# A change to a kernel

A Trainium2 kernel in Tile for eight cores. Each change is traced through the code before it is run; then its result is given, and at the end why.

## The inputs

From the reference program:

~~~python
kernel_name = 'mk_adaln_d1_jaxref_r4_08ee38'
~~~

The reference program's inputs, by name, type and shape, before any split over the cores:

~~~text
L0_attn_x: bfloat16 [4, 1024, 256]
L0_attn_wq: bfloat16 [256, 256]
L0_attn_bq: bfloat16 [256]
L0_attn_wk: bfloat16 [256, 256]
L0_attn_bk: bfloat16 [256]
L0_attn_wv: bfloat16 [256, 256]
L0_attn_bv: bfloat16 [256]
L0_attn_wg: bfloat16 [256, 256]
L0_attn_bg: bfloat16 [256]
L0_attn_wo: bfloat16 [256, 256]
L0_attn_bo: bfloat16 [256]
L0_attn_wd: bfloat16 [16, 256]
L0_attn_bd: bfloat16 [16]
L0_attn_gamma: bfloat16 [256]
L0_attn_beta: bfloat16 [256]
L0_ffn_norm_weight: bfloat16 [256]
L0_ffn_router_w: bfloat16 [8, 256]
L0_ffn_sw1: bfloat16 [256, 1024]
L0_ffn_sb1: bfloat16 [1024]
L0_ffn_sw2: bfloat16 [1024, 256]
L0_ffn_sb2: bfloat16 [256]
L0_ffn_ew1: bfloat16 [8, 256, 1024]
L0_ffn_eb1: bfloat16 [8, 1024]
L0_ffn_ew2: bfloat16 [8, 1024, 256]
L0_ffn_eb2: bfloat16 [8, 256]
L0_c: bfloat16 [4, 256]
L0_wmod: bfloat16 [256, 1536]
~~~

## The kernel

This version passes the check below. Parts that the changes do not touch are left out, as marked.

~~~python
import math
from contextlib import ExitStack, nullcontext
import ml_dtypes
import numpy as np
import concourse.bass as bass
import concourse.tile as tile
from concourse import mybir
from concourse.replica_groups import get_cc_xor_peer_info
from concourse.kernels.custom_comms.mesh import tile_mesh_allgather_device
F32 = mybir.dt.float32
BF = mybir.dt.bfloat16
I32 = mybir.dt.int32
U32 = mybir.dt.uint32
ACTF = mybir.ActivationFunctionType
ALU = mybir.AluOpType
AX = mybir.AxisListType
GROUPS = [list(range(8))]
BATCH = ("core_a", "core_b")
L_MIN = 1e-30
L_MAX = 1e30
ALPHA = 0.95
def input_shard_spec():
    d = {"L0_c": (BATCH, None), "L0_attn_x": (BATCH, None, None)}
    for n in ("wq", "wk", "wv", "wg", "wd"):
        d["L0_attn_" + n] = ("hbm", None)
    for n in ("bq", "bk", "bv", "bg", "bd", "gamma", "beta"):
        d["L0_attn_" + n] = ("hbm",)
    return d
def _tables():
# ... lines 30 to 55 left out
    small2 = np.concatenate([np.tile(np.arange(64.0), (128, 8)), (p[:, None] < p[None, :])], 1).astype(ml_dtypes.bfloat16)
    dlt = (p[:, None] + 128 * np.arange(7)[None, :]).astype(np.float32)
    dpos4 = 4.0 * np.maximum(p[:, None] - p[None, :], 0)
    f32t = np.concatenate(
        [dlt, (128.0 - p)[:, None], kone, np.tile(np.arange(8.0), (128, 1)), dpos4, np.ones((128, 128)) / 16384.0], 1
# ... lines 61 to 64 left out
    def __init__(self, tc, eng):
        self._tc, self._eng, self._last = tc, eng, None
    def __getattr__(self, name):
        fn = getattr(self._eng, name)
        def call(*a, **k):
            if self._last is None:
                self._last = fn(*a, **k)
            else:
                with self._tc.issue_after(self._last.ins):
                    self._last = fn(*a, **k)
            return self._last
        return call
def kernel(tc, ins, outs):
# ... lines 78 to 80 left out
    V, A, G, T = nc.vector, nc.scalar, nc.gpsimd, nc.tensor
# ... lines 82 to 87 left out
    with (
        tc.tile_pool(name="const", bufs=1) as cp,
        tc.tile_pool(name="wts", bufs=1) as wp,
        tc.tile_pool(name="work", bufs=2) as sp,
        tc.tile_pool(name="psS", bufs=2, space=bass.MemoryType.PSUM) as psS,
        tc.tile_pool(name="psO", bufs=2, space=bass.MemoryType.PSUM) as psO,
        tc.tile_pool(name="psG", bufs=2, space=bass.MemoryType.PSUM) as psG,
        ExitStack() as stack,
    ):
        def gen(name, dtype=F32):
            return psG.tile([128, 512 if dtype == F32 else 1024], dtype, name=name, tag="gen")
        def big(name, dtype=F32):
            return psS.tile([128, 1024 if dtype == F32 else 2048], dtype, name=name, tag="S")
        pid = nc.sync.partition_id()
        par = pid & 1
        attn_scope = tc.tile_pool(name="attn", bufs=1)
        ap = attn_scope.__enter__()
        setup = tc.tile_pool(name="setup", bufs=1)
        up = setup.__enter__()
        xf = g_("attn_x")
        xt = up.tile([128, 8, 256], BF, name="xt")
        small = cp.tile([128, small_np.shape[1]], BF, name="small")
        small2 = cp.tile([128, small2_np.shape[1]], BF, name="small2")
        f32t = cp.tile([128, f32_np.shape[1]], F32, name="f32t")
        ropet = ap.tile([128, 2, 1024], BF, name="ropet")
        wl = [up.tile([128, 256], BF, name=f"wl{i}") for i in range(4)]
        wmodA = up.tile([128, 2, 512], BF, name="wmodA")
        wmodB = ap.tile([128, 2, 1024], BF, name="wmodB")
        cT = up.tile([128, 2], BF, name="cT")
        bqk = up.tile([128, 2], BF, name="bqk")
        wdl = up.tile([8, 256], BF, name="wdl")
        brow = ap.tile([128, 2, 128], BF, name="brow")
        bdr = up.tile([128, 8], BF, name="bdr")
        gbr = ap.tile([128, 2, 128], BF, name="gbr")
        def bcast(ap1d, n):
            return ap1d.unsqueeze(0).to_broadcast([n, ap1d.shape[0]])
# ... lines 124 to 145 left out
        xo = cp.tile([128, 4, 256], BF, name="xo")
        nc.sync.dma_start(out=xo[:], in_=xflat[bass.ds(par * 512, 512), :].rearrange("(t p) e -> p t e", p=128))
        wol = cp.tile([128, 2, 2, 128], BF, name="wol")
        wo_v = g_("attn_wo")[:, :].rearrange("(t p) e -> p t e", p=128)
        for gg in range(2):
# ... lines 151 to 153 left out
        rwl = cp.tile([8, 256], BF, name="rwl")
        nc.sync.dma_start(out=rwl[:], in_=g_("ffn_router_w")[:, :])
        b1l = cp.tile([72, 128], BF, name="b1l")
        nc.sync.dma_start(out=b1l[0:64, :], in_=g_("ffn_eb1")[:, :].rearrange("e (j p) -> (e j) p", p=128))
        nc.sync.dma_start(out=b1l[64:72, :], in_=g_("ffn_sb1")[:].rearrange("(j p) -> j p", p=128))
        b2l = cp.tile([9, 256], BF, name="b2l")
        nc.sync.dma_start(out=b2l[0:8, :], in_=g_("ffn_eb2")[:, :])
        nc.sync.dma_start(out=b2l[8:9, :], in_=g_("ffn_sb2")[:].unsqueeze(0))
        nwl = cp.tile([128, 2], BF, name="nwl")
        nc.sync.dma_start(out=nwl[:], in_=g_("ffn_norm_weight")[:].rearrange("(k p) -> p k", p=128))
        nw = cp.tile([128, 2], F32, name="nw")
        bo = cp.tile([128, 256], BF, name="bo")
        nc.sync.dma_start(out=bo[:], in_=bcast(g_("attn_bo")[:], 128))
        w1 = wp.tile([128, 9, 2, 1024], BF, name="w1")
        w2 = wp.tile([128, 9, 8, 256], BF, name="w2")
# ... lines 169 to 173 left out
        ident = small[:, 0:128]
# ... lines 175 to 185 left out
        dummy = cp.tile([128, 512], BF, name="dummy")
        V.memset(dummy[:], 0.5)
        cst = cp.tile([128, 8], F32, name="cst")
        for j, v in enumerate((1e-5, 1e-8, -5.0 * math.log(2.0), 1e-30, 1.0, math.log(ALPHA))):
            V.memset(cst[:, j:j + 1], v)
        EPS5, EPS8, B5LN2, TINY, ONE, LNA = (cst[:, j:j + 1] for j in range(6))
        kTall = ap.tile([128, 8, 1024], BF, name="kTm")
        kTm = [[kTall[:, 4 * g + j, :] for j in range(4)] for g in range(2)]
        qaug = [ap.tile([128, 8, 4, 32], BF, name=f"qaug{g}") for g in range(2)]
        v1 = ap.tile([128, 8, 8, 17], BF, name="v1")
# ... lines 196 to 202 left out
        def rsqrt_act(dst, src, eps, n, scale=1.0, tag="rs"):
            t = sp.tile([128, n], F32, name=tag, tag=tag)
            A.activation(t[:], src, ACTF.Ln, bias=eps, scale=scale)
            A.activation(dst, t[:], ACTF.Exp, scale=-0.5)
        def sigmoid_act(dst, src, n, tag):
            t = sp.tile([128, n], F32, name=tag, tag=tag)
            V.tensor_scalar(t[:], src, -1.0, 40.0, ALU.mult, ALU.min)
            A.activation(t[:], t[:], ACTF.Exp)
            A.activation(t[:], t[:], ACTF.Ln, bias=ONE)
            A.activation(dst, t[:], ACTF.Exp, scale=-1.0)
        WT = [ap.tile([128, 2, 512], BF, name=f"WT{i}") for i in range(2)]
        def make_WT(i):
            for k in range(2):
                pw = gen("pw")
                T.matmul(pw[:], wl[i][:, 128 * k:128 * k + 128], pad, start=True, stop=True)
                A.activation(WT[i][:, k, :], pw[:], ACTF.Copy)
        xh = up.tile([128, 8, 256], BF, name="xh")
        stt = up.tile([128, 8, 6], F32, name="stt")
        mv = up.tile([128, 8, 2], F32, name="mv")
        rstd = up.tile([128, 8], F32, name="rstd")
        hT = ap.tile([128, 2, 1024], BF, name="hT")
        sg = up.tile([128, 2], F32, name="sg")
        def warm(n, pool=None):
            pd_ = psO.tile([128, 512], F32, name="pwarm", tag="og") if pool is None else big("pwarm")
            for _ in range(n):
                T.matmul(pd_[:, 0:512], dummy[:, 0:128], dummy[:], start=True, stop=True)
        warm(11)
        def fill(n, rhs):
            wtile = psO.tile([128, 512], F32, name="pfill", tag="og")
            for _ in range(n):
                T.matmul(wtile[:, 0:256], dummy[:, 0:128], rhs, start=True, stop=True)
        nmr = up.tile([128, 8], F32, name="nmr")
        scT = up.tile([128, 2], BF, name="scT")
        sac = cp.tile([128, 4], F32, name="sac")
        bcol = cp.tile([128, 4, 2], F32, name="bcol")
        scB = ap.tile([128, 2, 128], BF, name="scB")
        QTall = ap.tile([128, 2, 1024], BF, name="QTall")
        QT = [QTall[:, g, :] for g in range(2)]
        QTa = [ap.tile([128, 1024], BF, name=f"QTa{g}") for g in range(2)]
        ksq = [ap.tile([128, 2], F32, name=f"ksq{g}") for g in range(2)]
        def proj_mm(g, i, hf, r, k, pp):
            T.matmul(pp[:], WT[i][:, k, 256 * g + 128 * r:256 * g + 128 * r + 128], hT[:, k, 512 * hf:512 * hf + 512], start=(k == 0), stop=(k == 1))
        def proj_a(g, i, hf, pp):
            t1 = sp.tile([128, 512], BF, name="t1", tag="t1", bufs=3)
            V.scalar_tensor_tensor(t1[:], pp[:], bcol[:, 2 * g, i:i + 1], ropet[:, 0, 512 * hf:512 * hf + 512], ALU.add, ALU.mult)
            return t1
        def proj_b(g, i, hf, pp, t1):
            sl = slice(512 * hf, 512 * hf + 512)
            t2 = sp.tile([128, 512], BF, name="t2", tag="t2", bufs=3)
            V.scalar_tensor_tensor(t2[:], pp[:], bcol[:, 2 * g + 1, i:i + 1], ropet[:, 1, sl], ALU.add, ALU.mult)
            if i == 0:
                V.tensor_tensor(QT[g][:, sl], t1[:], t2[:], ALU.add)
            else:
                k_rows(g, sl, t1, t2)
                junk = sp.tile([128, 512], BF, name="junk", tag="junk", bufs=1)
                V.scalar_tensor_tensor(junk[:], t1[:], 1.0, t1[:], ALU.mult, ALU.mult, accum_out=ksq[g][:, hf:hf + 1])
        def k_rows(g, sl, t1, t2):
            for j in range(4):
                r = slice(32 * j, 32 * j + 32)
                eng = G if j > 0 else V
                eng.tensor_tensor(kTm[g][j][r, sl], t1[r, :], t2[r, :], ALU.add)
        def first_mm(i, hf):
            pb = [big("pp")[:, 0:512], psO.tile([128, 512], F32, name="pp1", tag="og")[:]]
            for r in range(2):
                for k in range(2):
                    T.matmul(pb[r], WT[i][:, k, 128 * r:128 * r + 128], hT[:, k, 512 * hf:512 * hf + 512], start=(k == 0), stop=(k == 1))
            return pb
        def first_t0(i, pb):
            t0 = sp.tile([128, 512], BF, name="t0", tag="t0")
            A.activation(t0[:], pb[0], ACTF.Identity, bias=bcol[:, 0, i:i + 1])
            return t0
        def k_bits(g):
            kb = sp.tile([128, 2, 4], BF, name="kb", tag="kb")
            for hf in range(2):
                V.tensor_scalar(kb[:, hf, :], blk, ksq[g][:, hf:hf + 1], None, ALU.mult)
            return kb
        def first_rope(i, hf, pb, t0, rows=True):
            sl = slice(512 * hf, 512 * hf + 512)
            t1 = sp.tile([128, 512], BF, name="t1", tag="t1", bufs=3)
            t2 = sp.tile([128, 512], BF, name="t2", tag="t2", bufs=3)
            V.scalar_tensor_tensor(t2[:], pb[1], bcol[:, 1, i:i + 1], ropet[:, 1, sl], ALU.add, ALU.mult)
            V.tensor_tensor(t1[:], t0[:], ropet[:, 0, sl], ALU.mult)
            if i == 0:
                V.tensor_tensor(QT[0][:, sl], t1[:], t2[:], ALU.add)
            elif rows:
                k_rows(0, sl, t1, t2)
            return t1, t2
        def first_ksq(hf, t0):
            junk = sp.tile([128, 512], BF, name="junk", tag="junk", bufs=1)
            A.activation(junk[:], t0[:], ACTF.Square, accum_out=ksq[0][:, hf:hf + 1])
        pn2s = [None, None]
        def q_norm_mm(g, q2, kb):
            pn2 = gen("pn2")
            for t in range(8):
                T.matmul(pn2[:, 4 * t:4 * t + 4], q2[:, 128 * t:128 * t + 128], blk, start=(t == 0), stop=True, skip_group_check=True)
            for hf in range(2):
                T.matmul(pn2[:, 32:36], ones_bf, kb[:, hf, :], start=False, stop=(hf == 1), skip_group_check=True)
            return pn2
        def q_norm_fin(g, pn2):
            k2 = sp.tile([128, 4], F32, name="k2", tag="k2")
            V.tensor_copy(k2[:], pn2[:, 32:36])
            pr = sp.tile([128, 8, 4], F32, name="pr", tag="pr")
            V.tensor_tensor(pr[:], pn2[:, 0:32].rearrange("p (t j) -> p t j", j=4), k2[:].unsqueeze(1).to_broadcast([128, 8, 4]), ALU.mult)
            A.activation(pr[:], pr[:], ACTF.Ln, bias=TINY, scale=1.0 / 1024.0)
            A.activation(qaug[g][:, :, :, 16], pr[:], ACTF.Exp, scale=0.5, bias=LNA)
        def q_square(g):
            q2 = sp.tile([128, 1024], BF, name="q2", tag="q2", bufs=1)
            V.tensor_tensor(q2[:], QT[g], QT[g], ALU.mult)
            return q2, k_bits(g)
        def q_shift(g):
            qa = qaug[g]
            pq = gen("pq", BF)
            for t in range(8):
                T.transpose(pq[:, 128 * t:128 * t + 128], qa[:, t, :, :].rearrange("p j c -> p (j c)"), ident)
            for hf in range(2):
                sl = slice(512 * hf, 512 * hf + 512)
                V.tensor_tensor(QTa[g][:, sl], QT[g][:, sl], pq[:, sl], ALU.add)
        hm = up.tile([128, 2], F32, name="hm")
        hmb = up.tile([128, 2, 128], BF, name="hmb")
        z = up.tile([128, 8], F32, name="z")
        pd = up.tile([128, 8], F32, name="pd")
        ld = ap.tile([128, 8], F32, name="ld")
        WvgT = ap.tile([128, 2, 256], BF, name="WvgT")
        wdT = up.tile([128, 2, 8], BF, name="wdT")
        Dh = ap.tile([128, 8, 128], BF, name="Dh")
        def decay_diag(h):
            (V if h == 0 else G).tensor_scalar(Dh[:, h, :], dpos4, ld[:, h:h + 1], None, ALU.mult)
        facl = up.tile([128, 8, 8], F32, name="facl")
        fac = ap.tile([128, 8, 8], F32, name="fac")
        Dq = fac[:, 7, :]
        ld4 = ap.tile([128, 8], F32, name="ld4")
        Vd = ap.tile([128, 28, 8, 17], BF, name="Vd")
        dbase = [0, 7, 13, 18, 22, 25, 27]
        def v_decay(g, d):
            n = 7 - d
            V.tensor_tensor(
                Vd[:, dbase[d]:dbase[d] + n, 4 * g:4 * g + 4, :],
                v1[:, d + 1:8, 4 * g:4 * g + 4, :],
                fac[:, d, 4 * g:4 * g + 4].unsqueeze(2).unsqueeze(1).to_broadcast([128, n, 4, 17]),
                ALU.mult,
            )
        last_mm = [None]
        def scores_of(kx, qx, dx, kt):
            ps = big("ps")
            tail = None
            for hf in range(2):
                diag = kt // 4 == hf
                tail = T.matmul(ps[:, 512 * hf:512 * hf + 512], kx[:, 128 * kt:128 * kt + 128], qx[:, 512 * hf:512 * hf + 512], start=True, stop=not diag, skip_group_check=True)
                if diag:
                    tail = T.matmul(ps[:, 128 * kt:128 * kt + 128], ident, dx, start=False, stop=True, skip_group_check=True)
            last_mm[0] = tail
            return ps
        def scores(h, kt):
            g, j = h // 4, h % 4
            return scores_of(kTm[g][j], QTa[g][:], Dh[:, h, :], kt)
        def aggr(t):
            V.bn_aggr(mv[:, t, :], stt[:, t, :])
        def x_hat(t):
            if t == 1:
                A.activation(xh[:, t, :], xt[:, t, :], ACTF.Identity, scale=rstd[:, t:t + 1], bias=nmr[:, t:t + 1])
            else:
                V.tensor_scalar(xh[:, t, :], xt[:, t, :], mv[:, t, 0:1], rstd[:, t:t + 1], ALU.subtract, ALU.mult)
        def w_mm(i):
            pws = [gen("pw"), gen("pw")]
            for k in range(2):
                T.matmul(pws[k][:], wl[i][:, 128 * k:128 * k + 128], pad, start=True, stop=True)
            return pws
        def w_out(i, k, pws):
            A.activation(WT[i][:, k, :], pws[k][:], ACTF.Copy)
        def flip(hf):
            px = [big("pxa", BF), psO.tile([128, 1024], BF, name="pxb", tag="og")]
            for t in range(4):
                for k in range(2):
                    T.transpose(px[k][:, 128 * t:128 * t + 128], xh[:, 4 * hf + t, 128 * k:128 * k + 128], ident)
            return px
        def h_in(hf, px, k):
            dst, src = hT[:, k, 512 * hf:512 * hf + 512], px[k][:, 0:512]
            if k == 0:
                A.activation(dst, src, ACTF.Identity, scale=sac[:, 2 + k:3 + k], bias=sac[:, k:k + 1])
            else:
                V.tensor_scalar(dst, src, sac[:, 2 + k:3 + k], sac[:, k:k + 1], ALU.mult, ALU.add)
        def v_mm(hf):
            pvv = gen("pvv") if hf == 0 else psO.tile([128, 512], F32, name="pvv1", tag="og")
            T.matmul(pvv[:].rearrange("p (t n) -> p t n", t=4), ones_bf[0:1, :], brow[0:1, 0, :].unsqueeze(1).to_broadcast([1, 4, 128]), start=True, stop=False, skip_group_check=True)
            for t4 in range(4):
                for k in range(2):
                    T.matmul(pvv[:, 128 * t4:128 * t4 + 128], hT[:, k, 512 * hf + 128 * t4:512 * hf + 128 * t4 + 128], WvgT[:, k, 0:128], start=False, stop=(k == 1), skip_group_check=True)
            return pvv
        def v_out(hf, pvv):
            dst, src = v1[:, 4 * hf:4 * hf + 4, :, 0:16], pvv[:].rearrange("p (t h c) -> p t h c", t=4, c=16)
            if hf == 0:
                A.activation(dst, src, ACTF.Copy)
            else:
                V.tensor_copy(dst, src)
        V, A, T = _InOrder(tc, nc.vector), _InOrder(tc, nc.scalar), _InOrder(tc, nc.tensor)
# ... lines 398 to 416 left out
        for ch in range(4):
# ... lines 418 to 464 left out
        q2s = sp.tile([128, 1024], BF, name="q2", tag="q2", bufs=1)
# ... lines 466 to 474 left out
        sgz = sp.tile([128, 8], F32, name="sgz", tag="sgz")
# ... lines 476 to 493 left out
        decay_diag(0)
        V.tensor_tensor(facl[:, 0:7, :], ld[:].unsqueeze(1).to_broadcast([128, 7, 8]), dlt.unsqueeze(2).to_broadcast([128, 7, 8]), ALU.mult)
        V.tensor_scalar(facl[:, 7, :], ld[:], d128, None, ALU.mult)
        V.tensor_scalar(ld4[:], ld[:], 4.0, None, ALU.mult)
# ... lines 498 to 503 left out
        V, A, T = nc.vector, nc.scalar, nc.tensor
        decay_diag(1)
        bc = cp.tile([128, 1024], F32, name="bc")
        gabo = cp.tile([128, 256], F32, name="gabo")
        def mod_rows(ch):
            pr = gen("pmr")
            for k in range(2):
                T.matmul(pr[:], scB[:, k, :], wmodB[:, k, 512 * ch:512 * ch + 512], start=(k == 0), stop=(k == 1))
            V.tensor_copy(bc[:, 512 * ch:512 * ch + 512], pr[:])
        def mod_floor():
            G.tensor_scalar(bc[:, 512:768], bc[:, 512:768], 1.0, None, ALU.add)
            for c0 in (0, 768):
                sgn = sp.tile([128, 256], F32, name="sgn", tag="sgn", bufs=1)
                v = bc[:, c0:c0 + 256]
                G.tensor_scalar(sgn[:], v, 0.0, 2.0, ALU.is_ge, ALU.mult)
                G.tensor_scalar(sgn[:], sgn[:], -1.0, None, ALU.add)
                G.tensor_tensor(v, v, sgn[:], ALU.mult)
                G.tensor_scalar(v, v, 0.25, None, ALU.max)
                G.tensor_tensor(v, v, sgn[:], ALU.mult)
            G.tensor_tensor(gabo[:], bc[:, 0:256], bo[:], ALU.mult)
            G.tensor_tensor(b2l[:], b2l[:], bc[0:9, 768:1024], ALU.mult)
            for q in range(2):
                G.tensor_tensor(w2[:, 8, 4 * q:4 * q + 4, :], w2[:, 8, 4 * q:4 * q + 4, :], bc[:, 768:1024].unsqueeze(1).to_broadcast([128, 4, 256]), ALU.mult)
        setup.__exit__(None, None, None)
        ptp = stack.enter_context(tc.tile_pool(name="pt", bufs=3, reuse_waits="tile"))
        slp = ptp
        krow = ptp.tile([128, 1024], F32, name="krow", bufs=1)
        nc.sync.dma_start(out=krow[:], in_=krow_d[:, :])
        gt = ap.tile([128, 8, 128], BF, name="gt")
        gz = ap.tile([128, 8, 128], BF, name="gz")
        ge = ap.tile([128, 8, 128], F32, name="ge")
        def g_half(hf):
            pg = gen("pgt")
            for t4 in range(4):
                for k in range(2):
                    T.matmul(pg[:, 128 * t4:128 * t4 + 128], hT[:, k, 512 * hf + 128 * t4:512 * hf + 128 * t4 + 128], WvgT[:, k, 128:256], start=(k == 0), stop=(k == 1), skip_group_check=True)
            V.tensor_tensor(gz[:, 4 * hf:4 * hf + 4, :], pg[:].rearrange("p (t c) -> p t c", t=4), brow[:, 1, :].unsqueeze(1).to_broadcast([128, 4, 128]), ALU.add)
            e = ge[:, 4 * hf:4 * hf + 4, :]
            V.tensor_scalar(e, gz[:, 4 * hf:4 * hf + 4, :], -1.0, 40.0, ALU.mult, ALU.min)
        def g_exp():
            A.activation(ge[:], ge[:], ACTF.Exp)
        def g_add():
            V.tensor_scalar(ge[:], ge[:], 1.0, None, ALU.add)
        def g_rec(t):
            V.reciprocal(ge[:, t, :], ge[:, t, :])
        gb = ap.tile([128, 8, 128], BF, name="gb")
        def g_mul():
            V.tensor_tensor(gz[:], gz[:], ge[:], ALU.mult)
        def g_mul2():
            V.tensor_tensor(gt[:], gz[:], gbr[:, 0, :].unsqueeze(1).to_broadcast([128, 8, 128]), ALU.mult)
            V.tensor_tensor(gb[:], gz[:], gbr[:, 1, :].unsqueeze(1).to_broadcast([128, 8, 128]), ALU.mult)
        woT = cp.tile([128, 2, 256], BF, name="woT")
        rwT = cp.tile([128, 2, 8], BF, name="rwT")
        b1c = cp.tile([128, 72], F32, name="b1c")
        xb = cp.tile([128, 4, 256], F32, name="xb")
        def consts_a():
            pwo = gen("pwo", BF)
            for gg in range(2):
                for mo in range(2):
                    T.transpose(pwo[:, 256 * gg + 128 * mo:256 * gg + 128 * mo + 128], wol[:, mo, gg, :], ident)
                T.transpose(pwo[:, 512 + 8 * gg:520 + 8 * gg], rwl[:, 128 * gg:128 * gg + 128], ident[0:8, 0:8])
            for gg in range(2):
                V.tensor_tensor(woT[:, gg, :], pwo[:, 256 * gg:256 * gg + 256], bc[:, 0:256], ALU.mult)
            V.tensor_copy(rwT[:].rearrange("p k n -> p (k n)"), pwo[:, 512:528])
        def consts_b():
            pb1 = gen("pb1", BF)
            T.transpose(pb1[:, 0:72], b1l[:], ident[0:72, 0:72])
            V.tensor_copy(b1c[:], pb1[:, 0:72])
            V.tensor_copy(nw[:], nwl[:])
            for t in range(4):
                G.tensor_tensor(xb[:, t, :], xo[:, t, :], gabo[:], ALU.add)
        pay = ap.tile([128, 8, 128], BF, name="pay")
        rcv = cp.tile([128, 2, 4, 128], BF, name="rcv")
        lG = ap.tile([128, 8, 8], F32, name="lG")
        lS = ap.tile([128, 8], F32, name="lS")
        def expo(ps):
            P = ptp.tile([128, 1024], BF, name="P", tag="P")
            A.activation(P[:], ps[:], ACTF.Exp, scale=0.25)
            return P
        def new_og():
            return psO.tile([128, 2, 8, 17], F32, name="og", tag="og")
        def weigh_of(vpast, vfut, kt, P, og):
            for qt in range(8):
                rhs, f = (vpast(qt), 0) if qt >= kt else (vfut(qt), 1)
                T.matmul(og[:, f, qt, :], P[:, 128 * qt:128 * qt + 128], rhs, start=(kt == 0 and qt == 0), stop=(kt == 7), skip_group_check=True)
        def weigh(h, kt, P, og):
            weigh_of(lambda q: v1[:, kt, h, :], lambda q: Vd[:, dbase[kt - q - 1] + q, h, :], kt, P, og)
        def finish_a(og, Dcol, l_out):
            o = sp.tile([128, 8, 17], F32, name="o", tag="o")
            V.tensor_copy(o[:], og[:, 0, :, :])
            V.scalar_tensor_tensor(o[:, 0:7, :], og[:, 1, 0:7, :], Dcol, o[:, 0:7, :], ALU.mult, ALU.add)
            V.tensor_scalar(l_out, o[:, :, 16], 1e-36, None, ALU.max)
            rl = sp.tile([128, 8], F32, name="rl", tag="rl")
            V.reciprocal(rl[:], l_out)
            on = sp.tile([128, 8, 16], F32, name="on", tag="on", bufs=6)
            sq = sp.tile([128, 8, 16], F32, name="sq", tag="sq")
            s2 = sp.tile([128, 2], F32, name="s2", tag="s2", bufs=3)
            V.scalar_tensor_tensor(on[:], o[:, :, 0:16], 1.0, rl[:].unsqueeze(2).to_broadcast([128, 8, 16]), ALU.mult, ALU.mult, accum_out=s2[:, 0:1])
            V.scalar_tensor_tensor(sq[:], on[:], 1.0, on[:], ALU.mult, ALU.mult, accum_out=s2[:, 1:2])
            return on, s2
        def finish_s(on, s2):
            pg = gen("pg")
            T.matmul(pg[:, 0:2], onesN, s2[:], start=True, stop=True)
            mg = sp.tile([128, 2], F32, name="mg", tag="mg", bufs=6)
            V.tensor_copy(mg[:], pg[:, 0:2])
            vr = sp.tile([128, 1], F32, name="vr", tag="vr", bufs=6)
            V.scalar_tensor_tensor(vr[:], mg[:, 0:1], mg[:, 0:1], mg[:, 1:2], ALU.mult, ALU.subtract)
            V.tensor_scalar(vr[:], vr[:], 0.0, -1.0, ALU.min, ALU.mult)
            return on, mg, vr
        def finish_b(cols, on, mg, vr):
            rg = sp.tile([128, 1], F32, name="rg", tag="rg")
            rsqrt_act(rg[:], vr[:], EPS5, 1, tag="rs2")
            V.scalar_tensor_tensor(on[:], on[:], mg[:, 0:1], gt[:, :, cols], ALU.subtract, ALU.mult)
            V.scalar_tensor_tensor(pay[:, :, cols], on[:], rg[:, 0:1], gb[:, :, cols], ALU.mult, ALU.add)
        def head_cols(h):
            return slice(16 * h, 16 * h + 16)
        def guard():
            lf = lG[:].rearrange("p j t -> p (j t)")
            ok = sp.tile([128, 64], F32, name="ok", tag="ok", bufs=1)
            okc = sp.tile([128, 1], F32, name="okc", tag="okc", bufs=1)
            V.tensor_scalar(ok[:], lf, L_MIN, None, ALU.is_ge)
            V.scalar_tensor_tensor(ok[:], lf, L_MAX, ok[:], ALU.is_le, ALU.mult, accum_out=okc[:])
            badb = sp.tile([128, 1], BF, name="badb", tag="badb", bufs=1)
            V.tensor_scalar(badb[:], okc[:], -1.0, 64.0, ALU.mult, ALU.add)
            pf = gen("pf")
            T.matmul(pf[0:1, 0:1], badb[:], ones_bf[:, 0:1], start=True, stop=True)
            fl = sp.tile([1, 1], I32, name="fl", tag="fl")
            V.tensor_copy(fl[:], pf[0:1, 0:1])
            return fl
        def redo(fl):
            fv = nc.values_load(fl[0:1, 0:1], min_val=0, max_val=8192)
            with tc.If(fv > 0):
                with tc.For_i(0, 8) as hv:
                    kc = slp.tile([128, 1024], BF, name="kc", tag="kc", bufs=1)
                    V.tensor_copy(kc[:], kTall[:, bass.ds(hv, 1), :].rearrange("p o n -> p (o n)"))
                    qc = slp.tile([128, 1024], BF, name="qc", tag="qc", bufs=1)
                    V.tensor_copy(qc[:], QTall[:, bass.ds(hv // 4, 1), :].rearrange("p o n -> p (o n)"))
                    sc1 = sp.tile([128, 2], F32, name="sc1", tag="sc1", bufs=1)
                    V.tensor_copy(sc1[:, 0:1], ld4[:, bass.ds(hv, 1)])
                    V.tensor_copy(sc1[:, 1:2], fac[:, 7, bass.ds(hv, 1)])
                    dc = slp.tile([128, 128], BF, name="dc", tag="dc", bufs=1)
                    V.tensor_copy(dc[:], Dh[:, bass.ds(hv, 1), :].rearrange("p o n -> p (o n)"))
                    vc = slp.tile([128, 8, 17], BF, name="vc", tag="vc", bufs=1)
                    V.tensor_copy(vc[:], v1[:, :, bass.ds(hv, 1), :].rearrange("p t o c -> p t (o c)"))
                    vdc = slp.tile([128, 28, 17], BF, name="vdc", tag="vdc", bufs=1)
                    V.tensor_copy(vdc[:], Vd[:, :, bass.ds(hv, 1), :].rearrange("p t o c -> p t (o c)"))
                    dmx = sp.tile([128, 8], F32, name="dmx", tag="dmx", bufs=1)
                    for qt in range(8):
                        ps = big("ps")
                        for hf in range(2):
                            T.matmul(ps[:, 512 * hf:512 * hf + 512], qc[:, 128 * qt:128 * qt + 128], kc[:, 512 * hf:512 * hf + 512], start=True, stop=True)
                        sc = ge[:].rearrange("p t c -> p (t c)")
                        V.tensor_scalar(sc, krow[:], -128.0 * qt, 0.0, ALU.add, ALU.max)
                        V.scalar_tensor_tensor(sc, sc, sc1[:, 0:1], ps[:], ALU.mult, ALU.add)
                        V.tensor_reduce(dmx[:, qt:qt + 1], sc, AX.X, ALU.max)
                    qa = qaug[0]
                    V.tensor_copy(qa[:, :, :, 16], dmx[:].unsqueeze(2).to_broadcast([128, 8, 4]))
                    pq = gen("pq", BF)
                    for t in range(8):
                        T.transpose(pq[:, 128 * t:128 * t + 128], qa[:, t, :, :].rearrange("p j c -> p (j c)"), ident)
                    qs = slp.tile([128, 1024], BF, name="qs", tag="qs", bufs=1)
                    V.tensor_tensor(qs[:], qc[:], pq[:], ALU.add)
                    og = gen("ogs")[:, 0:272].rearrange("p (f t c) -> p f t c", f=2, c=17)
                    for kt in range(8):
                        P = expo(scores_of(kc[:], qs[:], dc[:], kt))
                        weigh_of(lambda q: vc[:, kt, :], lambda q: vdc[:, dbase[kt - q - 1] + q, :], kt, P, og)
                    finish_b(bass.ds(hv * 16, 16), *finish_s(*finish_a(og, sc1[:, 1:2], lS[:])))
        def exchange():
            with tc.collective(replica_groups=GROUPS, shared_outs=[rcv[:]], sems=1, alternate_barrier_sems=True) as cc:
                (recv,) = cc.sems
                for arm in tc.SwitchCoreId([mybir.EngineType.Pool], n=128):
                    p = arm.logical % 2
                    peer = get_cc_xor_peer_info(arm.logical, 1, node_id_4=arm.node_id_4)
                    cc.remote_dma(rcv[:, 1], pay[:, 4 - 4 * p:8 - 4 * p, :], remote_sem=recv, pid=peer.peer_pid, routing_id=peer.peer_routing_id, dma_engine_mask=peer.peer_dma_mask)
                    cc.remote_dma(rcv[:, 0], pay[:, 4 * p:4 * p + 4, :], remote_sem=recv, pid=arm.pa.pnc, routing_id=arm.pa.rid, dma_engine_mask=peer.peer_dma_mask)
                cc.wait_inc(recv, 32, acquire=[rcv[:]])
        vd = [lambda d=d: v_decay(1, d) for d in range(7)]
        box = {}
        def pj(i, hf):
            def unit(r, k):
                if k == 0:
                    box["pp"] = gen("pp0")
                proj_mm(1, i, hf, r, k, box["pp"])
                if k == 1:
                    if r == 0:
                        box["t1"] = proj_a(1, i, hf, box["pp"])
                    else:
                        proj_b(1, i, hf, box["pp"], box["t1"])
            return [lambda r=r, k=k: unit(r, k) for r in range(2) for k in range(2)]
        def q_sq():
            box["q"] = q_square(1)
        def q_mm():
            q_norm_fin(1, q_norm_mm(1, *box["q"]))
        idle = lambda: None
        def decay_some(lo, hi):
            for h in range(lo, hi):
                decay_diag(h)
        def g_rec2(t):
            g_rec(t)
            g_rec(t + 1)
        bg = [lambda: decay_some(2, 4)]
        heads = [f for i, hf in ((1, 0), (1, 1), (0, 0), (0, 1)) for f in pj(i, hf)]
        for k, f in enumerate(heads):
            bg.append(f)
            if k % 4 == 3:
                bg.append(vd[k // 4])
        bg.append(lambda: (vd[4](), vd[5]()))
        bg += [q_sq, q_mm, vd[6], lambda: q_shift(1)]
        bg += [lambda: decay_some(4, 8), lambda: mod_rows(0), lambda: mod_rows(1), mod_floor, lambda: g_half(0), idle, lambda: g_half(1), g_exp, g_add]
        bg += [lambda t=t: g_rec2(t) for t in range(0, 8, 2)]
        bg += [g_mul, consts_a, idle, g_mul2, consts_b, idle, idle]
        its = [(h, kt) for h in range(8) for kt in range(8)]
        og, fin = None, None
        late = []
        for n, (h, kt) in enumerate(its):
            P = expo(sq_.pop(0))
            if n + 2 < len(its):
                sq_.append(scores(*its[n + 2]))
            if kt == 0:
                og = new_og()
            weigh(h, kt, P, og)
            if kt == 1 and fin is not None:
                mid = finish_a(fin[1], Dq[:, fin[0]:fin[0] + 1], lG[:, fin[0], :])
            elif bg:
                with tc.issue_after(last_mm[0].ins) if n + 2 < len(its) else nullcontext():
                    bg.pop(0)()
            elif late and kt != 0:
                finish_b(*late.pop(0))
            if kt == 3 and fin is not None:
                late.append((head_cols(fin[0]), *finish_s(*mid)))
            if kt == 7:
                fin = (h, og)
        while late:
            finish_b(*late.pop(0))
        r = finish_s(*finish_a(fin[1], Dq[:, 7:8], lG[:, 7, :]))
        fl = guard()
        finish_b(head_cols(7), *r)
# ... lines 741 to 746 left out
        fp = stack.enter_context(tc.tile_pool(name="ffn", bufs=2, reuse_waits="tile"))
        x2 = fp.tile([128, 4, 256], F32, name="x2", bufs=1)
        comb = cp.tile([128, 4, 9], F32, name="comb")
        over = cp.tile([128, 4, 8], F32, name="over")
        V.memset(comb[:, :, 8:9], 1.0)
        gbB = bc[:, 768:1024]
        HC = [dict(), dict()]
        def og1(name, dtype=F32):
            return psO.tile([128, 512 if dtype == F32 else 1024], dtype, name=name, tag="og")
        def pre_a(c):
            pt = gen("pt", BF)
            aT = fp.tile([128, 2, 2, 128], BF, name="aT", tag="aT")
            for tt in range(2):
                for gg in range(2):
                    T.transpose(pt[:, 256 * tt + 128 * gg:256 * tt + 128 * gg + 128], rcv[:, gg, 2 * c + tt, :], ident)
            A.activation(aT[:].rearrange("p t k n -> p (t k n)"), pt[:, 0:512], ACTF.Copy)
            po = og1("po")
            for tt in range(2):
                for gg in range(2):
                    T.matmul(po[:, 256 * tt:256 * tt + 256], aT[:, tt, gg, :], woT[:, gg, :], start=(gg == 0), stop=(gg == 1), skip_group_check=True)
            V.tensor_tensor(x2[:, 2 * c:2 * c + 2, :], po[:].rearrange("p (t n) -> p t n", t=2), xb[:, 2 * c:2 * c + 2, :], ALU.add)
        def pre_b(c):
            D = HC[c]
            mv2 = sp.tile([128, 2, 2], F32, name="mv2", tag="mv2")
            for tt in range(2):
                s6 = sp.tile([128, 6], F32, name="s6", tag="s6")
                V.bn_stats(s6[:], x2[:, 2 * c + tt, :])
                V.bn_aggr(mv2[:, tt, :], s6[:])
            r2 = sp.tile([128, 2], F32, name="r2", tag="r2")
            rsqrt_act(r2[:], mv2[:, :, 1], EPS5, 2, tag="rs3")
            h2 = fp.tile([128, 2, 256], F32, name="h2", tag="h2")
            hs = fp.tile([128, 256], F32, name="hs", tag="hs")
            ss = sp.tile([128, 2], F32, name="ss", tag="ss")
# ... lines 780 to 784 left out
            r3 = sp.tile([128, 2], F32, name="r3", tag="r3")
            rsqrt_act(r3[:], ss[:], EPS8, 2, scale=1.0 / 256.0, tag="rs4")
            nb = fp.tile([128, 2, 256], BF, name="nb", tag="nb")
# ... lines 788 to 792 left out
            nT = fp.tile([128, 2, 256], BF, name="nT", tag="nT")
# ... lines 794 to 797 left out
        def logits(c):
            if not pl_box:
                pl_box.append(og1("pl"))
            nT = HC[c]["nT"]
            for tt in range(2):
                t = 2 * c + tt
                for k in range(2):
                    T.matmul(pl_box[0][:, 8 * t:8 * t + 8], nT[:, k, 128 * tt:128 * tt + 128], rwT[:, k, :], start=(t == 0 and k == 0), stop=(k == 1), skip_group_check=True)
        S = fp.tile([128, 4, 8, 64], BF, name="S", bufs=1)
        combb = fp.tile([128, 4, 9], BF, name="combb", bufs=1)
        def route():
            pr = sp.tile([128, 4, 8], F32, name="prb", tag="prb")
            sigmoid_act(pr[:].rearrange("p t e -> p (t e)"), pl_box[0][:, 0:32], 32, "sgr")
            v8 = sp.tile([128, 4, 8], F32, name="v8", tag="v8")
            ix = sp.tile([128, 4, 8], U32, name="ix", tag="ix")
# ... lines 813 to 816 left out
            ixf = sp.tile([128, 4, 2], F32, name="ixf", tag="ixf")
            V.tensor_copy(ixf[:], ix[:, :, 0:2])
            io = iota8.unsqueeze(1).to_broadcast([128, 4, 8])
            eq = sp.tile([128, 2, 4, 8], F32, name="eq", tag="eq")
            for s in range(2):
                V.tensor_tensor(eq[:, s], io, ixf[:, :, s:s + 1].to_broadcast([128, 4, 8]), ALU.is_equal)
            sel = sp.tile([128, 4, 8], BF, name="sel", tag="sel")
# ... lines 824 to 827 left out
            posm = sp.tile([128, 4, 8], F32, name="posm", tag="posm")
# ... lines 829 to 832 left out
            den = sp.tile([128, 4, 1], F32, name="den", tag="den")
            V.scalar_tensor_tensor(den[:], v8[:, :, 0:1], 1e-6, v8[:, :, 1:2], ALU.add, ALU.add)
            V.reciprocal(den[:], den[:])
            w12 = sp.tile([128, 4, 2], F32, name="w12", tag="w12")
# ... lines 837 to 842 left out
        xg = fp.tile([128, 2, 8, 256], BF, name="xg", bufs=1)
# ... lines 844 to 857 left out
        CT = fp.tile([128, 2, 8, 128], BF, name="CT", bufs=1)
        wsl = fp.tile([128, 2, 8], F32, name="wsl", bufs=1)
        cbT = fp.tile([9, 512], BF, name="cbT", bufs=1)
# ... lines 861 to 882 left out
        def relu(dst, src, b, on_act):
            if on_act:
                A.activation(dst, src, ACTF.Relu, bias=b)
            else:
                V.tensor_scalar(dst, src, b, 0.0, ALU.add, ALU.max)
        def hidden(w1e, b1e, rhs, act=(0, 2, 4, 5, 6)):
            hh = fp.tile([128, 8, 256], BF, name="hh", tag="hh", bufs=4)
            for q in range(2):
                ph = big("ph")
                for j4 in range(4):
                    jj = q * 4 + j4
                    for k in range(2):
                        T.matmul(ph[:, 256 * j4:256 * j4 + 256], w1e[:, k, 128 * jj:128 * jj + 128], rhs(k), start=(k == 0), stop=(k == 1), skip_group_check=True)
                for j4 in range(4):
                    relu(hh[:, q * 4 + j4, :], ph[:, 256 * j4:256 * j4 + 256], b1e[:, q * 4 + j4:q * 4 + j4 + 1], q * 4 + j4 in act)
            return hh
        acc = []
        def shared(c):
            hh = hidden(w1[:, 8, :, :], b1c[:, 64:72], lambda k: HC[c]["nT"][:, k, :], (0, 1, 2, 4, 5, 6) if c == 0 else tuple(range(8)))
            if c == 0:
                acc.extend(gen(f"acc{tt}")[:].rearrange("p (c n) -> p c n", c=2) for tt in range(2))
            for tt in range(2):
                for jj in range(8):
                    T.matmul(acc[tt][:, c, :], hh[:, jj, 128 * tt:128 * tt + 128], w2[:, 8, jj, :], start=(c == 0 and jj == 0), stop=False, skip_group_check=True)
        def bias2():
            for c in range(2):
                for tt in range(2):
                    T.matmul(acc[tt][:, c, :], cbT[:, 256 * c + 128 * tt:256 * c + 128 * tt + 128], b2l[:], start=False, stop=False, skip_group_check=True)
        def hid_e(e):
            return hidden(w1[:, e, :, :], b1c[:, 8 * e:8 * e + 8], lambda k: xg[:, k, e, :])
        def out_half(e, hg, c, py, y, last):
            for jj in range(8):
                T.matmul(py[:, 256 * c:256 * c + 256], hg[:, jj, 128 * c:128 * c + 128], w2[:, e, jj, :], start=(jj == 0 and (c == 0 or last)), stop=(jj == 7), skip_group_check=True)
            V.scalar_tensor_tensor(y[:, c, :], py[:, 256 * c:256 * c + 256], wsl[:, c, e:e + 1], gbB, ALU.mult, ALU.mult)
        def new_y():
            return fp.tile([128, 2, 256], BF, name="y", tag="y", bufs=4)
        def out_e(e, hg):
            py = og1("py")
            y = new_y()
            for c in range(2):
                for jj in range(8):
                    T.matmul(py[:, 256 * c:256 * c + 256], hg[:, jj, 128 * c:128 * c + 128], w2[:, e, jj, :], start=(c == 0 and jj == 0), stop=(jj == 7), skip_group_check=True)
            for c in range(2):
                V.scalar_tensor_tensor(y[:, c, :], py[:, 256 * c:256 * c + 256], wsl[:, c, e:e + 1], gbB, ALU.mult, ALU.mult)
            return y
        def combine_half(e, y, c):
            for tt in range(2):
                r = slice(64 * tt, 64 * tt + 64)
                T.matmul(acc[tt][:, c, :], CT[r, c, e, :], y[r, c, :], start=False, stop=(e == 7), skip_group_check=True)
        def combine(e, y):
            for c in range(2):
                combine_half(e, y, c)
        def overflow_flag():
            ov = sp.tile([128, 1], F32, name="ov", tag="ov")
            ob2 = sp.tile([128, 32], F32, name="ob2", tag="ob2")
            V.tensor_scalar(ob2[:], over[:].rearrange("p t e -> p (t e)"), 0.0, None, ALU.is_gt)
            V.tensor_reduce(ov[:], ob2[:], AX.X, ALU.add)
            ovb = sp.tile([128, 1], BF, name="ovb", tag="ovb")
            V.tensor_copy(ovb[:], ov[:])
            pf = og1("pf2")
            T.matmul(pf[0:1, 0:1], ovb[:], ones_bf[:, 0:1], start=True, stop=True)
            f2 = sp.tile([1, 1], I32, name="f2", tag="f2")
            V.tensor_copy(f2[:], pf[0:1, 0:1])
            return f2
        def overflow(f2):
            fv2 = nc.values_load(f2[0:1, 0:1], min_val=0, max_val=4096)
            with tc.If(fv2 > 0):
                with tc.For_i(0, 8) as ev_:
                    b1x = sp.tile([128, 8], F32, name="b1x", tag="b1x", bufs=1)
                    ovx = sp.tile([128, 4], F32, name="ovx", tag="ovx", bufs=1)
                    V.tensor_copy(b1x[:], b1c[:, bass.ds(ev_ * 8, 8)])
                    V.tensor_copy(ovx[:], over[:, :, bass.ds(ev_, 1)].rearrange("p t o -> p (t o)"))
                    for c in range(2):
                        hh = hidden(w1[:, bass.ds(ev_, 1), :, :].rearrange("p o k n -> p (o k) n"), b1x[:], lambda k: HC[c]["nT"][:, k, :])
                        w2e = w2[:, bass.ds(ev_, 1), :, :].rearrange("p o k n -> p (o k) n")
                        for tt in range(2):
# ... lines 959 to 961 left out
                            tmp = fp.tile([128, 256], F32, name="hs", tag="hs")
# ... lines 963 to 965 left out
        evs = [fp.tile([128, 8, 512], BF, name=f"ev{c}", bufs=1) for c in range(2)]
        for c in range(2):
            G.memset(evs[c][:], 0.0)
        def send_half(cc, c):
            ob = fp.tile([128, 2, 256], BF, name="ob", tag="ob")
# ... lines 971 to 1028 left out
~~~

## The check

Each version is built for the chip and then run in the instruction-level simulator with its race detector on. The run must end, and the outputs must be finite and agree with the reference within bounds. A version can fail by a data race, a semaphore race, a deadlock, NaN or inf, wrong values, a read of memory that it has not written, or a refusal by the build. The simulator fills memory that was never written with NaN and refuses most reads of bytes that still belong to an earlier tile. Tile gives a tile its slot at its first write; tiles of one tag take their slots in the order in which the code first writes them, while other ready work may be reordered; a deadlock over slots is found when the kernel is built. The race detector takes semaphore waits and drains, with what follows from them, as order. Queue order serves between TensorE's matmuls and transposes, except in the row-tile case below; on another engine it does not order a compute instruction's write after an earlier compute instruction's read, whatever the distance. It also counts as data races, when nothing orders them, two engines on one PSUM bank and 32-partition quadrant, reads included; two matmuls from different row tiles of one tiling mode into one bank and quadrant; and two Pool instructions in which different Q7 cores both read or both write the same 16 partitions, the cores being counted from each operand's start partition. A wait on an engine's compute instruction covers its earlier compute instructions. Most reads of SBUF or PSUM bytes last written under another tensor's name are refused, padding included.

## Change 1, to the kernel above

~~~diff
--- before.py
+++ after.py
@@ -505,11 +505,13 @@
         decay_diag(1)
         bc = cp.tile([128, 1024], F32, name="bc")
         gabo = cp.tile([128, 256], F32, name="gabo")
-        def mod_rows(ch):
-            pr = gen("pmr")
-            for k in range(2):
-                T.matmul(pr[:], scB[:, k, :], wmodB[:, k, 512 * ch:512 * ch + 512], start=(k == 0), stop=(k == 1))
-            V.tensor_copy(bc[:, 512 * ch:512 * ch + 512], pr[:])
+        parts = {}
+        def mod_rows(ch, k):
+            if k == 0:
+                parts["m"] = gen("pmr")
+            T.matmul(parts["m"][:], scB[:, k, :], wmodB[:, k, 512 * ch:512 * ch + 512], start=(k == 0), stop=(k == 1))
+            if k == 1:
+                V.tensor_copy(bc[:, 512 * ch:512 * ch + 512], parts["m"][:])
         def mod_floor():
             G.tensor_scalar(bc[:, 512:768], bc[:, 512:768], 1.0, None, ALU.add)
             for c0 in (0, 768):
@@ -532,14 +534,16 @@
         gt = ap.tile([128, 8, 128], BF, name="gt")
         gz = ap.tile([128, 8, 128], BF, name="gz")
         ge = ap.tile([128, 8, 128], F32, name="ge")
-        def g_half(hf):
-            pg = gen("pgt")
-            for t4 in range(4):
+        def g_half(hf, q):
+            if q == 0:
+                parts["g"] = gen("pgt")
+            pg = parts["g"]
+            for t4 in (2 * q, 2 * q + 1):
                 for k in range(2):
                     T.matmul(pg[:, 128 * t4:128 * t4 + 128], hT[:, k, 512 * hf + 128 * t4:512 * hf + 128 * t4 + 128], WvgT[:, k, 128:256], start=(k == 0), stop=(k == 1), skip_group_check=True)
-            V.tensor_tensor(gz[:, 4 * hf:4 * hf + 4, :], pg[:].rearrange("p (t c) -> p t c", t=4), brow[:, 1, :].unsqueeze(1).to_broadcast([128, 4, 128]), ALU.add)
-            e = ge[:, 4 * hf:4 * hf + 4, :]
-            V.tensor_scalar(e, gz[:, 4 * hf:4 * hf + 4, :], -1.0, 40.0, ALU.mult, ALU.min)
+            if q == 1:
+                V.tensor_tensor(gz[:, 4 * hf:4 * hf + 4, :], pg[:].rearrange("p (t c) -> p t c", t=4), brow[:, 1, :].unsqueeze(1).to_broadcast([128, 4, 128]), ALU.add)
+                V.tensor_scalar(ge[:, 4 * hf:4 * hf + 4, :], gz[:, 4 * hf:4 * hf + 4, :], -1.0, 40.0, ALU.mult, ALU.min)
         def g_exp():
             A.activation(ge[:], ge[:], ACTF.Exp)
         def g_add():
@@ -556,15 +560,18 @@
         rwT = cp.tile([128, 2, 8], BF, name="rwT")
         b1c = cp.tile([128, 72], F32, name="b1c")
         xb = cp.tile([128, 4, 256], F32, name="xb")
-        def consts_a():
-            pwo = gen("pwo", BF)
-            for gg in range(2):
+        def consts_a(gg):
+            if gg == 0:
+                parts["w"] = gen("pwo", BF)
+            pwo = parts["w"]
+            if gg < 2:
                 for mo in range(2):
                     T.transpose(pwo[:, 256 * gg + 128 * mo:256 * gg + 128 * mo + 128], wol[:, mo, gg, :], ident)
-                T.transpose(pwo[:, 512 + 8 * gg:520 + 8 * gg], rwl[:, 128 * gg:128 * gg + 128], ident[0:8, 0:8])
-            for gg in range(2):
                 V.tensor_tensor(woT[:, gg, :], pwo[:, 256 * gg:256 * gg + 256], bc[:, 0:256], ALU.mult)
-            V.tensor_copy(rwT[:].rearrange("p k n -> p (k n)"), pwo[:, 512:528])
+            else:
+                for k in range(2):
+                    T.transpose(pwo[:, 512 + 8 * k:520 + 8 * k], rwl[:, 128 * k:128 * k + 128], ident[0:8, 0:8])
+                V.tensor_copy(rwT[:].rearrange("p k n -> p (k n)"), pwo[:, 512:528])
         def consts_b():
             pb1 = gen("pb1", BF)
             T.transpose(pb1[:, 0:72], b1l[:], ident[0:72, 0:72])
@@ -576,6 +583,8 @@
         rcv = cp.tile([128, 2, 4, 128], BF, name="rcv")
         lG = ap.tile([128, 8, 8], F32, name="lG")
         lS = ap.tile([128, 8], F32, name="lS")
+        vrA = ap.tile([128, 8], F32, name="vrA")
+        rgA = ap.tile([128, 8], F32, name="rgA")
         def expo(ps):
             P = ptp.tile([128, 1024], BF, name="P", tag="P")
             A.activation(P[:], ps[:], ACTF.Exp, scale=0.25)
@@ -595,26 +604,25 @@
             V.tensor_scalar(l_out, o[:, :, 16], 1e-36, None, ALU.max)
             rl = sp.tile([128, 8], F32, name="rl", tag="rl")
             V.reciprocal(rl[:], l_out)
-            on = sp.tile([128, 8, 16], F32, name="on", tag="on", bufs=6)
+            on = sp.tile([128, 8, 16], F32, name="on", tag="on", bufs=7)
             sq = sp.tile([128, 8, 16], F32, name="sq", tag="sq")
             s2 = sp.tile([128, 2], F32, name="s2", tag="s2", bufs=3)
             V.scalar_tensor_tensor(on[:], o[:, :, 0:16], 1.0, rl[:].unsqueeze(2).to_broadcast([128, 8, 16]), ALU.mult, ALU.mult, accum_out=s2[:, 0:1])
             V.scalar_tensor_tensor(sq[:], on[:], 1.0, on[:], ALU.mult, ALU.mult, accum_out=s2[:, 1:2])
             return on, s2
-        def finish_s(on, s2):
+        def finish_s(on, s2, vr):
             pg = gen("pg")
             T.matmul(pg[:, 0:2], onesN, s2[:], start=True, stop=True)
-            mg = sp.tile([128, 2], F32, name="mg", tag="mg", bufs=6)
+            mg = sp.tile([128, 2], F32, name="mg", tag="mg", bufs=7)
             V.tensor_copy(mg[:], pg[:, 0:2])
-            vr = sp.tile([128, 1], F32, name="vr", tag="vr", bufs=6)
-            V.scalar_tensor_tensor(vr[:], mg[:, 0:1], mg[:, 0:1], mg[:, 1:2], ALU.mult, ALU.subtract)
-            V.tensor_scalar(vr[:], vr[:], 0.0, -1.0, ALU.min, ALU.mult)
-            return on, mg, vr
-        def finish_b(cols, on, mg, vr):
-            rg = sp.tile([128, 1], F32, name="rg", tag="rg")
-            rsqrt_act(rg[:], vr[:], EPS5, 1, tag="rs2")
+            V.scalar_tensor_tensor(vr, mg[:, 0:1], mg[:, 0:1], mg[:, 1:2], ALU.mult, ALU.subtract)
+            V.tensor_scalar(vr, vr, 0.0, -1.0, ALU.min, ALU.mult)
+            return on, mg
+        def finish_r(rg, vr, n):
+            rsqrt_act(rg, vr, EPS5, n, tag=f"rs2_{n}")
+        def finish_b(cols, rg, on, mg):
             V.scalar_tensor_tensor(on[:], on[:], mg[:, 0:1], gt[:, :, cols], ALU.subtract, ALU.mult)
-            V.scalar_tensor_tensor(pay[:, :, cols], on[:], rg[:, 0:1], gb[:, :, cols], ALU.mult, ALU.add)
+            V.scalar_tensor_tensor(pay[:, :, cols], on[:], rg, gb[:, :, cols], ALU.mult, ALU.add)
         def head_cols(h):
             return slice(16 * h, 16 * h + 16)
         def guard():
@@ -667,7 +675,10 @@
                     for kt in range(8):
                         P = expo(scores_of(kc[:], qs[:], dc[:], kt))
                         weigh_of(lambda q: vc[:, kt, :], lambda q: vdc[:, dbase[kt - q - 1] + q, :], kt, P, og)
-                    finish_b(bass.ds(hv * 16, 16), *finish_s(*finish_a(og, sc1[:, 1:2], lS[:])))
+                    vr1 = sp.tile([128, 2], F32, name="vr1", tag="vr1", bufs=1)
+                    on, mg = finish_s(*finish_a(og, sc1[:, 1:2], lS[:]), vr1[:, 0:1])
+                    finish_r(vr1[:, 1:2], vr1[:, 0:1], 1)
+                    finish_b(bass.ds(hv * 16, 16), vr1[:, 1:2], on, mg)
         def exchange():
             with tc.collective(replica_groups=GROUPS, shared_outs=[rcv[:]], sems=1, alternate_barrier_sems=True) as cc:
                 (recv,) = cc.sems
@@ -709,12 +720,15 @@
                 bg.append(vd[k // 4])
         bg.append(lambda: (vd[4](), vd[5]()))
         bg += [q_sq, q_mm, vd[6], lambda: q_shift(1)]
-        bg += [lambda: decay_some(4, 8), lambda: mod_rows(0), lambda: mod_rows(1), mod_floor, lambda: g_half(0), idle, lambda: g_half(1), g_exp, g_add]
-        bg += [lambda t=t: g_rec2(t) for t in range(0, 8, 2)]
-        bg += [g_mul, consts_a, idle, g_mul2, consts_b, idle, idle]
+        bg += [lambda: (decay_some(4, 8), g_half(0, 0)), lambda: g_half(0, 1), lambda: g_half(1, 0), lambda: g_half(1, 1)]
+        bg += [lambda: mod_rows(0, 0), lambda: (g_exp(), mod_rows(0, 1)), g_add, lambda: (g_rec2(0), mod_rows(1, 0)), lambda: mod_rows(1, 1)]
+        bg += [lambda: (mod_floor(), g_rec2(2)), lambda: g_rec2(4), lambda: g_rec2(6), g_mul, lambda: consts_a(0), lambda: consts_a(1), g_mul2, lambda: consts_a(2), consts_b]
         its = [(h, kt) for h in range(8) for kt in range(8)]
         og, fin = None, None
         late = []
+        def fin_b():
+            h, on, mg = late.pop(0)
+            finish_b(head_cols(h), rgA[:, h:h + 1], on, mg)
         for n, (h, kt) in enumerate(its):
             P = expo(sq_.pop(0))
             if n + 2 < len(its):
@@ -727,17 +741,23 @@
             elif bg:
                 with tc.issue_after(last_mm[0].ins) if n + 2 < len(its) else nullcontext():
                     bg.pop(0)()
-            elif late and kt != 0:
-                finish_b(*late.pop(0))
+            elif late and n >= 48:
+                if n == 48:
+                    finish_r(rgA[:, 0:5], vrA[:, 0:5], 5)
+                elif n == 60:
+                    finish_r(rgA[:, 5:7], vrA[:, 5:7], 2)
+                elif late[0][0] < 5 or n > 60:
+                    fin_b()
             if kt == 3 and fin is not None:
-                late.append((head_cols(fin[0]), *finish_s(*mid)))
+                late.append((fin[0], *finish_s(*mid, vrA[:, fin[0]:fin[0] + 1])))
             if kt == 7:
                 fin = (h, og)
         while late:
-            finish_b(*late.pop(0))
-        r = finish_s(*finish_a(fin[1], Dq[:, 7:8], lG[:, 7, :]))
+            fin_b()
+        on, mg = finish_s(*finish_a(fin[1], Dq[:, 7:8], lG[:, 7, :]), vrA[:, 7:8])
         fl = guard()
-        finish_b(head_cols(7), *r)
+        finish_r(rgA[:, 7:8], vrA[:, 7:8], 1)
+        finish_b(head_cols(7), rgA[:, 7:8], on, mg)
         warm(14, big)
         redo(fl)
         exchange()
~~~

### Trace

1. The hunks in order.
 - `mod_rows(ch, k)`: split in two calls, with PSUM tile `pmr` (tag `gen`, 2 slots) held in `parts["m"]`; writes `bc`.
 - `g_half(hf, q)`: split in two, `pgt` (tag `gen`) held in `parts["g"]`; writes `gz`, `ge`.
 - `consts_a(gg)`: split in three, `pwo` (tag `gen`) held in `parts["w"]`; writes `woT`, `rwT`.
 - New tiles `vrA`, `rgA`, [128, 8] F32 in pool `attn`.
 - `finish_a`, `finish_s`, `finish_r`, `finish_b`: `on` and `mg` get 7 buffers; variance goes to a passed column, and the reciprocal root to `rg` through `finish_r`, tag `rs2_{n}`.
 - `redo`: new tile `vr1` [128, 2] for one head.
 - `bg` list: new order and length; the `idle` entries go.
 - Main loop: `finish_r` at `n == 48` (columns 0:5) and `n == 60` (5:7); `fin_b` elsewhere from 48 on.
 - Tail: `finish_r` for column 7, then `finish_b`.

2. `mod_rows` split. Does the open accumulation survive other work on tag `gen`? The k=0 matmul starts the bank and k=1 adds to the same tile. A `pg` from `finish_s` between the calls would take the other of two slots, in another bank, so its `start=True` clears nothing of `pmr`. The PSUM page of the Trainium skill limits the clearing to the bank containing the output. The copy to `bc` follows k=1 and Tile supplies the wait.

3. `g_half` split. For q=0, `t4` is 0 and 1; for q=1, 2 and 3. Each group runs k=0, k=1 consecutively before the next group's `start` clears bits, so no partial sum is overwritten. The `tensor_tensor` reading all of `pg` runs at q=1, after all four blocks. `gz` and `ge` halves 0 and 1 are both written before `g_exp` in the list.

4. `consts_a` split. At gg=0 the transposes fill columns 0 to 255, gg=1 256 to 511, gg=2 512 to 527. VectorE reads block 0 while TensorE may next write block 1 of the same bank: is that a bank conflict? Both accesses belong to one tile, and Tile serializes a same-bank pair of two engines within a tensor. Transposes overwrite, so cleared bits lose nothing. `bc[:, 0:256]` is scaled after `mod_floor` in the list, as before. Each `pwo` column read has been written.

5. `finish_s` and `finish_a`. `vr` is now an AP such as `vrA[:, h:h+1]`, and the two V instructions write it, in place the second time. Operands are F32 SBUF on VectorE, legal. Heads 0 to 6 can each hold one `on` and one `mg`; 7 buffers cover that. Head 7's `on` is written after the `while late` loop in trace order, when slots have been released.

6. `redo`. `vr1[:, 0:1]` is written by `finish_s`, read by `finish_r`, which writes `vr1[:, 1:2]`; then `finish_b` reads it. Complete in each trip. The `pr` of the `gen` tag is not involved.

7. `bg` length. Entries:
 - `decay_some(2, 4)`: 1.
 - `heads`: 4 calls of `pj`, each 4 units, 16; plus `vd[k // 4]` at k = 3, 7, 11, 15, 4. Running total 21.
 - `(vd[4](), vd[5]())`: 22.
 - `q_sq, q_mm, vd[6], q_shift(1)`: 26.
 - `(decay_some(4, 8), g_half(0, 0))`, `g_half(0, 1)`, `g_half(1, 0)`, `g_half(1, 1)`: 30.
 - `mod_rows(0, 0)`, `(g_exp(), mod_rows(0, 1))`, `g_add`, `(g_rec2(0), mod_rows(1, 0))`, `mod_rows(1, 1)`: 35.
 - `(mod_floor(), g_rec2(2))`, `g_rec2(4)`, `g_rec2(6)`, `g_mul`, `consts_a(0)`, `consts_a(1)`, `g_mul2`, `consts_a(2)`, `consts_b`: 44.

8. Where each entry runs. The branch `if kt == 1 and fin is not None` takes the iteration away from `elif bg`. At n=1 `fin` is still None, so `bg` is popped. `fin` is set at n=7. From there the lost iterations are n = 9, 17, 25, 33, 41, 49, 57. Numbering entries from 0:
 - n = 0 to 8: entries 0 to 8.
 - n = 10 to 16: entries 9 to 15.
 - n = 18 to 24: entries 16 to 22.
 - n = 26 to 32: entries 23 to 29.
 - n = 34 to 40: entries 30 to 36.
 - n = 42 to 48: entries 37 to 43.

 The iterations 0 to 47 offer 48 − 5 = 43 pops. Entry 43, the 44th, is `consts_b`, and it is popped at n = 48.

9. Does `finish_r(rgA[:, 0:5], vrA[:, 0:5], 5)` still run? It stands under `elif late and n >= 48:` with `if n == 48:`. At n = 48 (h=6, kt=0) the earlier arm `elif bg:` is true, since one entry remains, so the third arm is not entered. The value n = 48 does not recur, and no other printed line writes columns 0 to 4 of `rgA`: the remaining writers are `rgA[:, 5:7]` at n = 60 and `rgA[:, 7:8]` after the loop.

10. The readers. At n = 49 kt is 1, so `finish_a` for head 5 runs. At n = 50 `bg` is empty and `late` holds heads 0 to 4 (head 4 appended at n = 43). n is neither 48 nor 60 and `late[0][0]` is 0, below 5, so `fin_b` runs: `finish_b(head_cols(0), rgA[:, 0:1], on, mg)`. Its second instruction takes `rgA[:, 0:1]` as scalar, a column nobody has written. Heads 1 to 4 follow at n = 51 to 54 in the same way. `rgA` has had no write of any column at that point; this is the tile's first access.

11. The remaining trips. n = 55 finds `late` holding only head 5 (appended at n = 51) and does nothing; n = 60 writes columns 5 and 6 from `vrA`, written at n = 51 and 59, and n = 61, 62 run heads 5 and 6. Those are sound. The tail for head 7 writes `rgA[:, 7:8]` before reading it.

12. Slots on tag `gen`. `pg` is taken at n = 11, 19, 27, 35, 43, 51, 59. `pgt` is open from n = 29 to 30 and 31 to 32, `pmr` from 34 to 35 and 37 to 38, `pwo` from 44 to 47. At n = 35 the second `mod_rows` call precedes `finish_s`. At most two tiles are live, so no slot deadlock appears.

13. Weighing. The splits, buffer counts and `redo` close. The off-by-one between 44 entries and 43 pops before n = 48 drops the only write of `rgA[:, 0:5]`, in the traced program itself and therefore on every schedule. The forecast is a read of never-written memory at head 0's `finish_b`. NaN in `pay` would be the consequence if the read were let through, and a build refusal is a lesser possibility.

Verdict before the run: it reads memory that it has not written, or goes out of bounds (chance of passing: 2 in 100).

### Result

The version read memory that it had not written, or went out of bounds.

~~~text
concourse.bass_interp.WorkerFailure: Worker process crashed during simulation: 1 (exit code 1), 2 (exit code 1), 3 (exit code 1), 4 (exit code 1), 5 (exit code 1), 6 (exit code 1), 7 (exit code 1), 8 (exit code 1)
Worker 1 raised RuntimeError: Attempt to read data for sbuf tensor rgA_566 (id: 107) accessed memory that's uninitialized
(The other workers' errors are in this exception's `raised`, and on stderr.)
~~~

## Trying a fix

Step 9 found it: 44 entries of `bg` against 43 pops before n = 48 skip `finish_r(rgA[:, 0:5], ...)`. The message's `rgA_566` is that tile, read unwritten by step 10's `finish_b`. One entry fewer suffices: `consts_a(2)` and `consts_b()` share n = 47.

~~~diff
--- before.py
+++ after.py
@@ -723,5 +723,5 @@
         bg += [lambda: (decay_some(4, 8), g_half(0, 0)), lambda: g_half(0, 1), lambda: g_half(1, 0), lambda: g_half(1, 1)]
         bg += [lambda: mod_rows(0, 0), lambda: (g_exp(), mod_rows(0, 1)), g_add, lambda: (g_rec2(0), mod_rows(1, 0)), lambda: mod_rows(1, 1)]
-        bg += [lambda: (mod_floor(), g_rec2(2)), lambda: g_rec2(4), lambda: g_rec2(6), g_mul, lambda: consts_a(0), lambda: consts_a(1), g_mul2, lambda: consts_a(2), consts_b]
+        bg += [lambda: (mod_floor(), g_rec2(2)), lambda: g_rec2(4), lambda: g_rec2(6), g_mul, lambda: consts_a(0), lambda: consts_a(1), g_mul2, lambda: (consts_a(2), consts_b())]
         its = [(h, kt) for h in range(8) for kt in range(8)]
         og, fin = None, None
~~~

With 43 entries the list is empty after n = 47, so n = 48 writes `rgA[:, 0:5]` from variances finished by n = 43, before the reads at n = 50 to 54. Columns 5 to 7 were already written in time. The merged entry uses `pwo` and then `pb1`, which fit the two slots of `gen`, and adds no memory. What remains is a second fault hidden behind the early stop, such as a race or a wrong value in the split work; none is visible. Chance of passing: 90 in 100.

The patched version passed the check.

The run confirms that 43 entries free n = 48 for the first `finish_r`; the patched version was not run on a chip. The patch cures the fault: columns 0 to 4 are now written before their readers. It gives up only the separate trip of `consts_b`. The tests `n == 48` and `n == 60` still depend on the length of `bg`, with nothing to check it, so one more entry would bring the fault back.

## Why change 1 failed

The rule is that bytes are to be written before they are read, since most reads of unwritten bytes are refused; it comes from the stated check and the message. Before the change `finish_b` kept it by itself: it filled its own `rg` through `rsqrt_act` just before using it.

A chip would be harmed (not run): the code scales five heads of `pay` by whatever bytes `rgA` held. `guard` looks only at `lG`.

The trace in hindsight. The forecast was right, and steps 7 to 10 decided it. The first message settles the tile, not the column. The patched version's run also bears out, in the simulator, the split `mod_rows`, `g_half` and `consts_a` and the seven buffers, since it keeps their code; the patch changes only the trip in which `consts_b` is called. The argument leaned on no left-out lines.

To carry over. When a computation is tied to an exact loop index behind an `elif` that drains a work list, count the list's entries against the iterations that can pop them, and check that the trip with that index still reaches the arm.
